# A change to a kernel

A Trainium2 kernel in raw Bass. Each change is traced through the code before it is run; then its result is given, and at the end why.

## The inputs

From the reference program:

~~~python
kernel_name = 'mk_gps_d2_gnn_r8_0c73e1'
~~~

The reference program's inputs, by name, type and shape:

~~~text
x: float32 [6250, 256]
src: int32 [200000]
dst: int32 [200000]
L0_gnn_W: float32 [256, 64]
L0_gnn_b: float32 [64]
L0_gnn_a_src: float32 [4, 64]
L0_gnn_a_dst: float32 [4, 64]
L0_mix_w_qkv: float32 [768, 256, 5]
L0_mix_bn_gamma: float32 [768]
L0_mix_bn_beta: float32 [768]
L0_mix_w_dw: float32 [768, 1, 5]
L0_mix_w_pw: float32 [768, 32, 1]
L0_mix_w_res: float32 [256, 512, 1]
L0_mix_b_res: float32 [256]
L0_ffn_Wg: float32 [256, 8]
L0_ffn_bg: float32 [8]
L0_ffn_bias: float32 [8]
L0_ffn_W1: float32 [8, 256, 512]
L0_ffn_b1: float32 [8, 512]
L0_ffn_W2: float32 [8, 512, 256]
L0_ffn_b2: float32 [8, 256]
L1_gnn_W: float32 [256, 256]
L1_gnn_attn_fc: float32 [4, 128]
L1_gnn_ln_gamma: float32 [256]
L1_gnn_ln_beta: float32 [256]
L1_gnn_ffn_w: float32 [256, 256]
L1_gnn_ffn_b: float32 [256]
L1_mix_Wqkv: float32 [256, 768]
L1_mix_Wproj: float32 [256, 256]
L1_mix_bproj: float32 [256]
L1_mix_ln_g: float32 [256]
L1_mix_ln_b: float32 [256]
L1_mix_Wg1: float32 [256, 64]
L1_mix_bg1: float32 [64]
L1_mix_Wg2: float32 [64, 256]
L1_mix_bg2: float32 [256]
L1_ffn_Wr: float32 [256, 8]
L1_ffn_br: float32 [8]
L1_ffn_W1: float32 [8, 256, 256]
L1_ffn_b1: float32 [8, 256]
L1_ffn_g1: float32 [8, 256]
L1_ffn_be1: float32 [8, 256]
L1_ffn_m1: float32 [8, 256]
L1_ffn_v1: float32 [8, 256]
L1_ffn_W2: float32 [8, 256, 256]
L1_ffn_b2: float32 [8, 256]
L1_ffn_g2: float32 [8, 256]
L1_ffn_be2: float32 [8, 256]
L1_ffn_m2: float32 [8, 256]
L1_ffn_v2: float32 [8, 256]
L1_ffn_Wo: float32 [8, 256, 256]
L1_ffn_bo: float32 [8, 256]
~~~

## The kernel

This version passes the check below. Parts that the changes do not touch are left out, as marked.

~~~python
import math
import numpy as np
import concourse.bass as bass
from concourse import mybir
from contextlib import ExitStack, contextmanager
F32 = mybir.dt.float32
BF16 = mybir.dt.bfloat16
I32 = mybir.dt.int32
U32 = mybir.dt.uint32
ALU = mybir.AluOpType
ACT = mybir.ActivationFunctionType
AX = mybir.AxisListType
ds = bass.ds
P = 128
N = 6250
# ... lines 16 to 21 left out
KT = 8
STEP_RING = 4
SPREAD_RING = 2
# ... lines 25 to 27 left out
D = 256
NTP = NT + NT % 2
NPAD = NTP * P
HALF2 = NTP // 2
AW = 260
# ... lines 33 to 39 left out
class Chain:
    def __init__(self, eng, sem, per=0, turn=None):
        self.eng, self.sem, self.n, self.per, self.turn = eng, sem, 0, per, turn
# ... lines 43 to 46 left out
    def wait(self):
        if self.turn is None:
            self.eng.wait_ge(self.sem, self.n)
        else:
# ... lines 51 to 65 stand in the diff
    link(nc.vector.tensor_reduce(peaks[:, 4:5], peaks[:, 0:4], AX.X, ALU.max))
    link(nc.vector.tensor_scalar(peaks[:, 4:5], peaks[:, 4:5], 1.0 / LOWER, 0.95, ALU.mult, ALU.add))
    link(nc.vector.tensor_scalar(g.passes[:, :], peaks[0:1, 4:5], 1.0, float(MOST_PASSES), ALU.max, ALU.min))
def stage_constants(nc, g, ctx):
    def sb(name, shape, dt=F32):
        return ctx.enter_context(nc.sbuf_tensor(name, shape, dt))
# ... lines 72 to 74 left out
    g.before = sb("before", [P, P])
# ... lines 76 to 79 left out
    with stage(nc) as own:
        made = own.enter_context(semaphore(nc, "iotas_made"))
        chain = own.enter_context(semaphore(nc, "const_chain"))
        with nc.Block() as block:
            @block.gpsimd
            def _(pool):
                nc.gpsimd.iota(g.iota_row[:, :], pattern=[[1, P]], base=0, channel_multiplier=0,
                               allow_small_or_imprecise_dtypes=True).then_inc(made, 1)
                nc.gpsimd.iota(g.lane[:, :], pattern=[[0, 1]], base=0, channel_multiplier=1,
                               allow_small_or_imprecise_dtypes=True).then_inc(made, 1)
                nc.gpsimd.memset(g.ones[:, :], 1.0).then_inc(made, 1)
            @block.vector
            def _(dve):
                dve.wait_ge(made, 3)
                nc.vector.tensor_scalar(g.ident[:, :], g.iota_row[:, :], g.lane[:, :], None, ALU.is_equal)
                nc.vector.tensor_scalar(g.ident_h[:, :], g.iota_row[:, :], g.lane[:, :], None, ALU.is_equal)
                nc.vector.memset(g.never[:, :], -BIG)
                nc.vector.tensor_scalar(g.before[:, :], g.iota_row[:, :], g.lane[:, :], None, ALU.is_gt)
# ... lines 98 to 104 left out
def stage_sort(nc, g, x, src, dst, ctx, slots_in):
    def sbp(name, shape, dt=F32):
        return ctx.enter_context(nc.sbuf_tensor(name, shape, dt))
# ... lines 108 to 127 left out
    with stage(nc) as own:
        def sb(name, shape, dt=F32):
            return own.enter_context(nc.sbuf_tensor(name, shape, dt))
        def sem(name):
            return own.enter_context(semaphore(nc, name))
# ... lines 133 to 140 left out
        zero = sb("zero", [P, NT])
# ... lines 142 to 153 left out
        ps = own.enter_context(nc.psum_tensor("ps_keys", [P, 4, 512], F32))
# ... lines 155 to 159 left out
        cleared, loaded, iotas, counted = sem("last_cleared"), sem("edges_loaded"), sem("sort_iotas"), sem("blocks_counted")
        sums, ends, ends_t, past_ready, blocks_of = sem("count_sums"), sem("ends_made"), sem("ends_turned"), sem("past_ready"), sem("pair_blocks")
        chain, signed = sem("sort_chain"), sem("lane_signed")
# ... lines 163 to 169 left out
        at = [0, 0]
# ... lines 171 to 320 left out
                def finish(h):
                    phase[h] += 1
                    dve.sem_inc(done[h], 1)
# ... lines 324 to 410 left out
        def sb(name, shape, dt=F32):
            return own.enter_context(nc.sbuf_tensor(name + tag, shape, dt))
        def sem(name):
            return own.enter_context(semaphore(nc, name + tag))
        got = sb("got", [P, STEP_RING, KT, width])
        st_idx = sb("st_idx", [P, STEP_RING, KT], I32)
        spread = sb("spread", [P, SPREAD_RING, KT * P], BF16)
# ... lines 418 to 428 left out
        weights = ps_w[:, 0:KT * 4].rearrange("p (k c) -> p k c", c=4)
# ... lines 430 to 437 left out
        summed, added, chain, cleared = sem("summed"), sem("added"), sem("z_chain"), sem("acc_cleared")
# ... lines 439 to 441 left out
        block = own.enter_context(nc.Block())
# ... lines 443 to 480 left out
            def load(turn, r, first):
                i = turn * STEP_RING + r
                if not (first and r < SPREAD_RING):
                    sp.wait_ge(hot_t_ready, i - (SPREAD_RING - 1))
                sp.dma_start(spread[:, r % SPREAD_RING, :], row_list[ds(i, 1), :].to_broadcast([P, KT * P])).then_inc(spread_in[r % SPREAD_RING], 16)
# ... lines 486 to 655 left out
def stage_lower(nc, g, tag, acc):
    with stage(nc) as own:
        low = own.enter_context(nc.sbuf_tensor("low" + tag, [P, NT, 4], F32))
        chain = own.enter_context(semaphore(nc, "lower_chain" + tag))
        with nc.Block() as block:
            @block.vector
            def _(dve):
                link = Chain(dve, chain)
                sums = acc[:, :].rearrange("p (t w) -> p t w", w=AW)[:, 0:NT, 256:AW]
                bounds = g.rows[:, :].rearrange("p (t c) -> p t c", c=8)[:, 0:NT, 4:8]
                link(nc.vector.tensor_scalar(low[:, :, :], sums, LEAST, LOWER, ALU.is_lt, ALU.mult))
                nc.vector.tensor_tensor(bounds, bounds, low[:, :, :], ALU.subtract)
def aggregate_passes(nc, g, tag, table, width, shared, acc, top, guest):
    _, passes = nc.values_load_multi_w_load_instructions(g.passes[0:1, 0:1], min_val=1, max_val=MOST_PASSES)
    with nc.Fori(0, passes[0]):
        stage_aggregate(nc, g, tag, table, width, shared, g.rows, g.row_list, acc, top, guest)
# ... lines 672 to 711 stand in the diff
    M = 6
    PART = 10
    wq, gam, bet, bd, wr, br = mix.wq, mix.gam, mix.bet, mix.bd, mix.wr, mix.br
    with stage(nc) as own:
        def sb(name, shape, dt=F32):
            return own.enter_context(nc.sbuf_tensor(name, shape, dt))
        def sem(name):
            return own.enter_context(semaphore(nc, name))
        def pb(name, shape):
            return own.enter_context(nc.psum_tensor(name, shape, F32))
        wl = sb("wl", [P, 2, 72])
        wt = sb("wt", [64, 256])
# ... lines 724 to 726 left out
        bias = sb("bias_bc", [P, 72])
# ... lines 728 to 745 left out
        row = sb("row0", [P, NTP, 72])
# ... lines 747 to 752 left out
        loaded, chain, prepared, biased = sem("w0_loaded"), sem("f0_chain"), sem("w0_prepared"), sem("b0_ready")
# ... lines 754 to 758 left out
        rooted, logged, tail, wide = sem("n0_rooted"), sem("n0_logged"), sem("log_in"), sem("b_wide_ready")
        xs_ready, turned, staged = sem("xs_ready"), sem("xs_turned"), sem("xs_staged")
        rowed, row_ready, rows_done, written, factors = sem("row_mm"), sem("row_ready"), sem("rows_done"), sem("row_out"), sem("factors")
# ... lines 762 to 822 left out
            def _(pool):
                nc.gpsimd.memset(bd[:, :, :], 0.0).then_inc(bd0, 1)
                pool.wait_ge(maxes, 1)
                nc.gpsimd.partition_all_reduce(allmax[:, :], colmax[:, :], P, bass.bass_isa.ReduceOp.max).then_inc(reduced, 1)
# ... lines 827 to 1001 left out
class BallMix:
# ... lines 1003 to 1006 left out
    def __init__(self, nc, g, mix):
        self.nc, self.g, self.mix = nc, g, mix
    def enter(self, own):
        nc = self.nc
        def sb(name, shape, dt=F32):
            return own.enter_context(nc.sbuf_tensor(name, shape, dt))
        def sem(name):
            return own.enter_context(semaphore(nc, name))
# ... lines 1015 to 1028 left out
        self.eps = sb("mix_eps", [P, 1])
        self.log_eps = sb("mix_log_eps", [P, 1])
        self.banks = own.enter_context(nc.psum_tensor("ps_mix", [P, 3, 512], F32))
# ... lines 1032 to 1037 left out
        self.chain, self.logged, self.based = sem("mix_chain"), sem("mix_logged"), sem("mix_based")
# ... lines 1039 to 1044 left out
    def load(self, sp, turn, r):
        if r == 0 and self.has(turn):
            if self.later_than(turn, 1):
                sp.wait_ge(self.h_made, turn * 2)
            sp.dma_start(self.xin[:, :, :], self.mix.f_t[ds(turn, 1), :, :, :].rearrange("o p c n -> (o p) c n")).then_inc(self.x_in, 16)
    def tensor(self, pe, turn, r):
        nc, A, B, C = self.nc, self.banks[:, 0, :], self.banks[:, 1, :], self.banks[:, 2, :]
# ... lines 1052 to 1190 left out
def stage_l0_join(nc, g, x, mix, acc):
# ... lines 1192 to 1194 left out
    with stage(nc) as own:
        def sem(name):
            return own.enter_context(semaphore(nc, name))
        def sb(name, shape):
            return own.enter_context(nc.sbuf_tensor(name, shape, F32))
# ... lines 1200 to 1204 left out
        f3, f3r, n4, th, chain = sem("f3"), sem("f3r"), sem("n4"), sem("th"), sem("fx_chain")
        ft_ready, sq, edge, back, told = sem("ft_ready"), sem("ft_sq"), sem("x_edge"), sem("x_back"), sem("x_told")
        with nc.Block() as block:
            @block.sync
            def _(sp):
                half = NT // 2
                sp.dma_start(x2[:, 0:half, :], x[0:half * P, :].rearrange("(t p) d -> p t d", p=P)).then_inc(back, 16)
                sp.dma_start(x2[:, half:NT - 1, :], x[half * P:(NT - 1) * P, :].rearrange("(t p) d -> p t d", p=P)).then_inc(back, 16)
                sp.wait_ge(edge, 1)
                sp.dma_start(x2[0:LAST, NT - 1, :], x[(NT - 1) * P:N, :]).then_inc(back, 16)
# ... lines 1215 to 1246 left out
            def _(act):
# ... lines 1248 to 1254 left out
                nc.scalar.activation(s4[:, :], s4[:, :], ACT.Sqrt).then_inc(th, 1)
                act.wait_ge(th, 1)
                nc.scalar.activation(s3[:, :], s4[:, :], ACT.Tanh).then_inc(th, 1)
SUP = 7
SW = SUP * P
HW = SW // 2
# ... lines 1261 to 1267 stand in the diff
    with stage(nc) as own:
        def sb(name, shape, dt=F32):
            return own.enter_context(nc.sbuf_tensor(name + tag, shape, dt))
        def sem(name):
            return own.enter_context(semaphore(nc, name + tag))
        def pb(name, shape):
            return own.enter_context(nc.psum_tensor(name + tag, shape, F32))
        wl = sb("wl", [P, 2, width])
        bias = sb("bias_bc", [P, width])
        fill(own, wl, bias)
        xs = sb("xs", [P, 2, D])
        st = sb("st", [P, 2, 2, P])
        row = sb("row", [P, 2, width])
# ... lines 1281 to 1287 stand in the diff
                def _(sp):
                    side(sp)
            @block.scalar
            def _(act):
                def stage(turn, r, first):
                    i = turn * 2 + r
                    act.wait_ge(turned, i + 1)
                    if not first:
                        act.wait_ge(rowed, i - 1)
# ... lines 1297 to 1299 left out
                stage(0, 0, True)
                stage(0, 1, True)
# ... lines 1302 to 1307 stand in the diff
                    i = turn * 2 + r
                    pool.wait_ge(staged, i + 1)
                    nc.gpsimd.tensor_copy(g.xt[:, :, ds(i * P, P)], st[:, r, :, :]).then_inc(kept, 1)
                if keep_xt:
# ... lines 1312 to 1344 left out
            def _(dve):
                def norm(turn, r, first):
# ... lines 1347 to 1349 left out
                    nc.vector.tensor_scalar(xs[:, r, :], source(i),
                                            g.mean[:, ds(i, 1)], g.rstd[:, ds(i, 1)], ALU.subtract, ALU.mult).then_inc(xs_ready, 1)
                def finish(turn, r, first):
                    i = turn * 2 + r
                    dve.wait_ge(rowed, i + 1)
                    if out is None:
# ... lines 1356 to 1362 stand in the diff
                def both(turn, first, last=False):
                    for r in range(2):
                        if not last:
                            norm(turn + 1, r, False)
                        finish(turn, r, first)
                norm(0, 0, True)
                norm(0, 1, True)
                both(0, True)
# ... lines 1371 to 1377 stand in the diff
    with nc.allow_non_contiguous_dma(reason="columns of weights"), nc.Block() as block:
        @block.sync
        def _(sp):
            for to, of in pairs:
                sp.dma_start(to, of).then_inc(loaded, 16)
# ... lines 1383 to 1390 stand in the diff
                    nc.vector.memset(bias[:, :], 0.0)
                    return
                dve.wait_ge(loaded, 16 * (len(pairs) + len(parts)))
                link(nc.vector.tensor_copy(bias[:, :], parts[0][:, :]))
                for part in parts[1:]:
                    link(nc.vector.tensor_tensor(bias[:, :], bias[:, :], part[:, :], ALU.add))
def stage_softmax8(nc, g, comb):
    with stage(nc) as own:
        m = own.enter_context(nc.sbuf_tensor("m_soft", [P, NTP], F32))
        chain = own.enter_context(semaphore(nc, "soft_chain"))
        dif, exped = own.enter_context(semaphore(nc, "soft_dif")), own.enter_context(semaphore(nc, "soft_exp"))
        lg = comb[:, :].rearrange("p (t e) -> p t e", e=8)
        wide = m[:, :].unsqueeze(2).to_broadcast([P, NTP, 8])
# ... lines 1404 to 1414 left out
            def _(act):
                act.wait_ge(dif, 1)
                nc.scalar.activation(lg, lg, ACT.Exp).then_inc(exped, 1)
SLOT_TILES = -(-((2 * N + EXPERTS * (P - 1)) // P) // 4) * 4
WIDE_E = 512
def stage_route(nc, g, comb):
    with stage(nc) as own:
        def sb(name, shape, dt=F32):
            return own.enter_context(nc.sbuf_tensor(name, shape, dt))
        def sem(name):
            return own.enter_context(semaphore(nc, name))
# ... lines 1426 to 1429 left out
        at = sb("at8", [P, NTP])
        member = sb("member8", [P, NTP, 8])
        cum = sb("cum8", [P, NTP, 8])
        zero = sb("zero50", [P, NTP])
# ... lines 1434 to 1444 left out
        chain, dif, exped, iotas, counted = sem("top_chain"), sem("top_dif"), sem("top_exp"), sem("route_iota"), sem("counted8")
# ... lines 1446 to 1451 left out
            def _(pool):
                nc.gpsimd.iota(tile_no[:, :], pattern=[[1, SLOT_TILES]], base=0, channel_multiplier=0,
                               allow_small_or_imprecise_dtypes=True).then_inc(iotas, 1)
            @block.scalar
            def _(act):
                act.wait_ge(dif, 1)
                nc.scalar.activation(m[1], m[1], ACT.Exp).then_inc(exped, 1)
# ... lines 1459 to 1519 left out
        def sem(name):
            return own.enter_context(semaphore(nc, name))
# ... lines 1522 to 1525 left out
        ready, weights = sem("row_to_send"), sem("expert_weights_in")
# ... lines 1527 to 1569 left out
def stage_experts(nc, g, slots_in, y_rows):
# ... lines 1571 to 1573 left out
    with stage(nc) as own:
        def sb(name, shape, dt=F32):
            return own.enter_context(nc.sbuf_tensor(name, shape, dt))
        def sem(name):
            return own.enter_context(semaphore(nc, name))
# ... lines 1579 to 1582 left out
        xt = sb("xt_e", [P, 2, 2, P])
# ... lines 1584 to 1587 left out
        loaded = [sem(f"x_in{r}") for r in range(RING)]
# ... lines 1589 to 1612 left out
        with nc.Block() as block:
# ... lines 1614 to 1697 left out
            def _(dve):
                def bias(turn, r, new, first):
# ... lines 1700 to 1704 left out
                    nc.vector.tensor_tensor(h[:, r % 2, :], ps_h[:, r % 2, :],
                                            g.b1s[:, :, :].rearrange("p a n -> p (a n)")[:, ds(e * WIDE_E, WIDE_E)], ALU.add).then_inc(h_ready, 1)
                def keep_y(turn, r, new, first):
# ... lines 1708 to 1710 left out
                    if not first:
                        dve.wait_ge(out[r], turn * 16)
# ... lines 1713 to 1719 stand in the diff
        got = own.enter_context(nc.sbuf_tensor("got_y", [P, 2, 2, SUP, D], F32))
        added, used = sem("y_added"), sem("y_used")
        stats = own.enter_context(nc.sbuf_tensor("stats_2", [P, NTP, 6], F32))
        sd = own.enter_context(nc.sbuf_tensor("sd_2", [P, NTP], F32))
        counted, chain, spread, rooted = sem("stat_got_2"), sem("stat_chain_2"), sem("spread_2"), sem("rooted_2")
        back = [sem("y_back0"), sem("y_back1")]
        with nc.Block() as block:
            @block.sync
            def _(sp):
                def load(s):
# ... lines 1730 to 1732 left out
                    for k in range(2):
                        at = k * NPAD + s * SW
                        sp.dma_start(got[:, s % 2, k, 0:whole, :], y_rows[at:at + whole * P, :].rearrange("(t p) d -> p t d", p=P))\
                            .then_inc(back[s % 2], 16)
                        if whole < SUP:
                            sp.dma_start(got[0:LAST, s % 2, k, whole, :], y_rows[at + whole * P:at + whole * P + LAST, :]).then_inc(back[s % 2], 16)
                load(0)
# ... lines 1740 to 1745 stand in the diff
                    act.wait_ge(spread, k + 1)
                    nc.scalar.activation(sd[:, :], sd[:, :], ACT.Sqrt).then_inc(rooted, 1)
            @block.vector
            def _(dve):
# ... lines 1750 to 1777 left out
                nc.vector.tensor_scalar(sd[:, :], g.var[:, :], 1e-5, None, ALU.add).then_inc(spread, 1)
                dve.wait_ge(rooted, 1)
                link(nc.vector.reciprocal(g.rstd[:, :], sd[:, :]))
                link(nc.vector.tensor_tensor(sd[:, :], g.rstd[:, :], g.rstd[:, :], ALU.mult))
                link(nc.vector.tensor_tensor(sd[:, :], sd[:, :], g.var[:, :], ALU.mult))
# ... lines 1783 to 1822 stand in the diff
                    last.then_inc(made, 1)
                pe.wait_ge(wide, 2)
                for c in range(2):
                    last = nc.tensor.matmul(psb[:, 0:64], bet_w[:, c, :], g1[:, c, :], start=(c == 0), stop=(c == 1))
# ... lines 1827 to 1845 stand in the diff
            return own.enter_context(semaphore(nc, name))
        raw = sb("w_raw", [P, 2, D])
        gam = sb("gam_f", [P, 2])
        bet = sb("bet_f", [P, 2])
        bet_w = sb("bet_wide_f", [P, 2, P])
        bb = sb("b_bc_f", [P, D])
        psb = own.enter_context(nc.psum_tensor("ps_bf", [P, 512], F32))
        loaded, biased, wide = sem("f_loaded"), sem("f_biased"), sem("f_spread")
        with nc.allow_non_contiguous_dma(reason="columns of weights"), nc.Block() as block:
            @block.sync
            def _(sp):
                sp.dma_start(raw[:, :, :], w.rearrange("(c p) n -> p c n", p=P)).then_inc(loaded, 16)
                sp.dma_start(gam[:, :], gamma.rearrange("(c p) -> p c", p=P)).then_inc(loaded, 16)
                sp.dma_start(bet[:, :], beta.rearrange("(c p) -> p c", p=P)).then_inc(loaded, 16)
                sp.dma_start(bb[:, :], b.rearrange("(o n) -> o n", o=1).to_broadcast([P, D])).then_inc(loaded, 16)
                sp.wait_ge(loaded, 64)
            @block.tensor
            def _(pe):
                pe.wait_ge(loaded, 64)
                pe.wait_ge(wide, 2)
# ... lines 1866 to 1873 stand in the diff
                    nc.vector.tensor_scalar(wl[:, c, :], raw[:, c, :], gam[:, c:c + 1], None, ALU.mult)
# ... lines 1875 to 1881 stand in the diff
        def sb(name, shape, dt=F32):
            return own.enter_context(nc.sbuf_tensor(name, shape, dt))
        def sem(name):
# ... lines 1885 to 1893 stand in the diff
        colmax = sb("colmax_2", [P, 8])
        allmax = sb("allmax_2", [P, 8])
        ps_x = pb("ps_x_2", [P, 2, 512])
        ps_r = pb("ps_r_2", [P, 2, 512])
        xs_ready, turned, staged = sem("xs_ready_2"), sem("xs_turned_2"), sem("xs_staged_2")
        rowed, row_ready, row_read = sem("row_mm_2"), sem("row_ready_2"), sem("row_read_2")
        written = [sem(f"row_out{r}_2") for r in range(ROWS)]
        reduced, maxes, chain = sem("max_reduced_2"), sem("run_max_2"), sem("turn_chain_2")
# ... lines 1902 to 1951 left out
            def _(pool):
                pool.wait_ge(maxes, 1)
                nc.gpsimd.partition_all_reduce(allmax[:, :], colmax[:, :], P, bass.bass_isa.ReduceOp.max).then_inc(reduced, 1)
# ... lines 1955 to 1994 left out
        def sb(name, shape, dt=F32):
            return own.enter_context(nc.sbuf_tensor(name, shape, dt))
        def sem(name):
            return own.enter_context(semaphore(nc, name))
# ... lines 1999 to 2003 left out
        psb = own.enter_context(nc.psum_tensor("ps_kb", [P, 512], F32))
        loaded, made, seen, wide, spread = sem("mix_loaded"), sem("k_made"), sem("k_seen"), sem("k_wide"), sem("k_spread")
        chain, gelued, biased, kept, masked, lowered = sem("k_chain"), sem("gelued"), sem("x_biased"), sem("mix_kept"), sem("masked"), sem("k_lowered")
        with nc.allow_non_contiguous_dma(reason="row of bias"), nc.Block() as block:
# ... lines 2008 to 2023 left out
            def _(act):
                nc.scalar.activation(hg[:, :], hg[:, :], ACT.Gelu).then_inc(gelued, 1)
# ... lines 2026 to 2065 left out
class GateMix:
# ... lines 2067 to 2070 left out
    def __init__(self, nc, g, mix):
        self.nc, self.g, self.mix = nc, g, mix
    def enter(self, own):
        nc = self.nc
        def sb(name, shape, dt=F32):
            return own.enter_context(nc.sbuf_tensor(name, shape, dt))
        def sem(name):
            return own.enter_context(semaphore(nc, name))
# ... lines 2079 to 2089 left out
        self.banks = own.enter_context(nc.psum_tensor("ps_gate_mix", [P, 4, 512], F32))
# ... lines 2091 to 2105 left out
    def out_tile(self, turn, r, behind=0):
# ... lines 2107 to 2115 left out
        nc, mix = self.nc, self.mix
# ... lines 2117 to 2148 left out
        nc, mix, bank, h = self.nc, self.mix, self.banks, r // 2
# ... lines 2150 to 2233 left out
        nc, mix, bank = self.nc, self.mix, self.banks
# ... lines 2235 to 2262 left out
        def sb(name, shape, dt=F32):
            return own.enter_context(nc.sbuf_tensor(name, shape, dt))
        def sem(name):
            return own.enter_context(semaphore(nc, name))
# ... lines 2267 to 2272 left out
        chain, peak, reduced, low, exped = sem("l1m_chain"), sem("peak"), sem("peak_all"), sem("ex_in"), sem("ex_out")
# ... lines 2274 to 2276 left out
            def _(sp):
                for s in range(SUPS):
                    if s >= 2:
                        sp.wait_ge(wh_used, s - 1)
                    sp.dma_start(wh[:, s % 2, :, :], table[s * SW:(s + 1) * SW, 0:D].rearrange("(t p) d -> p t d", p=P)).then_inc(wh_in[s % 2], 16)
            @block.gpsimd
            def _(pool):
                pool.wait_ge(peak, 1)
                nc.gpsimd.partition_all_reduce(ga[:, :], gm[:, :], P, bass.bass_isa.ReduceOp.max).then_inc(reduced, 1)
            @block.scalar
            def _(act):
                act.wait_ge(low, 1)
                nc.scalar.activation(ex[:, :, :], ex[:, :, :], ACT.Exp).then_inc(exped, 1)
# ... lines 2290 to 2311 left out
        def sb(name, shape):
            return own.enter_context(nc.sbuf_tensor(name, shape, F32))
        def sem(name):
            return own.enter_context(semaphore(nc, name))
        self.ws = sb("ws_f", [P, 2, 3, 2, D])
        self.par_in = sb("par_in", [P, 2, 5, EXPERTS * 2])
        self.bias = sb("bo_f", [P, EXPERTS * D])
        self.w_in = [sem("wf_even_in"), sem("wf_odd_in")]
        self.p_in, self.b_in = sem("bn_in"), sem("bo_in")
    def load(self, sp, pair, par):
        for k in range(3):
            for c in range(2):
                sp.dma_start(self.ws[:, par, k, c, :], self.views[k][ds((pair * 2 + par) * 2 + c, 1), :, :].rearrange("o p n -> (o p) n"))\
                  .then_inc(self.w_in[par], 16)
    def first(self, sp):
        self.load(sp, 0, 0)
        with self.nc.allow_non_contiguous_dma(reason="channel columns"):
# ... lines 2329 to 2337 left out
        def sb(name, shape, dt=F32):
            return own.enter_context(nc.sbuf_tensor(name, shape, dt))
        def sem(name):
            return own.enter_context(semaphore(nc, name))
# ... lines 2342 to 2349 left out
        root, ready, chain = sem("bnf_root"), sem("bnf_ready"), sem("bnf_chain")
        biased, saved = sem("x_biased_f"), sem("saved")
# ... lines 2352 to 2477 left out
def build_all(nc, A, out):
# ... lines 2479 to 2483 left out
    slots_in = nc.dram_tensor("slots_in", [SLOT_TILES * P, D + 1], F32).ap()
    y_rows = nc.dram_tensor("y_rows", [2 * NPAD + SLOT_TILES * P, D], F32).ap()
    table1 = nc.dram_tensor("table1", [NPAD, AW], F32).ap()
    with ExitStack() as ctx:
# ... lines 2488 to 2490 left out
        g.rows = ctx.enter_context(nc.sbuf_tensor("rows", [P, NTP * 8], F32))
        g.top = ctx.enter_context(nc.sbuf_tensor("top", [P, KT, 4], F32))
        g.x = ctx.enter_context(nc.sbuf_tensor("x_res", [P, NTP, D], F32))
        g.mean = ctx.enter_context(nc.sbuf_tensor("ln_mean", [P, NTP], F32))
        g.rstd = ctx.enter_context(nc.sbuf_tensor("ln_rstd", [P, NTP], F32))
        g.var = ctx.enter_context(nc.sbuf_tensor("ln_var", [P, NTP], F32))
        stage_sort(nc, g, A["x"], A["src"], A["dst"], ctx, slots_in)
        with ExitStack() as mid:
# ... lines 2499 to 2504 left out
            with ExitStack() as own:
                g.xt = own.enter_context(nc.sbuf_tensor("xt0", [P, 2, NPAD], F32))
                stage_ln_stats(nc, g, "_0")
                stage_l0_tables(nc, g, (A["L0_gnn_W"], A["L0_gnn_W_t"], A["L0_gnn_b"], A["L0_gnn_a_src_t"], A["L0_gnn_a_dst_t"]), table0, mix,
                                (A["L0_mix_w_qkv_t"], A["L0_mix_bn_gamma"], A["L0_mix_bn_beta"], A["L0_mix_w_dw_mid"],
                                 A["L0_mix_w_pw_t"], A["L0_mix_w_res_t"], A["L0_mix_b_res"]))
            with ExitStack() as own:
# ... lines 2512 to 2535 stand in the diff
            mix = Space()
            mix.f_t, mix.x_t, mix.h_t = ball_rows, x_rows, hidden_rows
# ... lines 2538 to 2565 stand in the diff
            stage_softmax8(nc, g, comb)
            stage_ffn(nc, g, comb, ffn, out)
# ... lines 2568 to 2593 left out
~~~

## The check

Each version is built for the chip and then run in the instruction-level simulator with its race detector on. The run must end, and the outputs must be finite and agree with the reference within bounds. A version can fail by a data race, a semaphore race, a deadlock, NaN or inf, wrong values, a read of memory that it has not written, or a refusal by the build. The simulator fills memory that was never written with NaN and refuses most reads of bytes that still belong to an earlier tile.

## Change 1, to the kernel above

~~~diff
--- before.py
+++ after.py
@@ -51,15 +51,24 @@
             self.eng.wait_ge(self.sem, self.turn * self.per + self.n)
     def end(self):
         assert self.turn is None or self.n == self.per, (self.n, self.per)
+held = []
 @contextmanager
 def semaphore(nc, name):
     handle = nc.alloc_semaphore(name)
-    yield handle
-    nc.clear_and_free_semaphores([handle])
+    if held:
+        held[-1].append(handle)
+        yield handle
+    else:
+        yield handle
+        nc.clear_and_free_semaphores([handle])
 @contextmanager
 def stage(nc):
     with ExitStack() as own:
         own.callback(nc.all_engine_barrier)
+        def clear_all():
+            nc.clear_and_free_semaphores(held.pop())
+        held.append([])
+        own.callback(clear_all)
         yield own
 def count_passes(nc, g, link, peaks):
     link(nc.vector.tensor_tensor(peaks[:, 0:4], peaks[:, 0:4], peaks[:, 4:8], ALU.add))
@@ -672,40 +681,52 @@
         stage_lower(nc, g, tag, acc)
 LIM = 0.9999899864196777
 ATANH_LIM = 0.5 * math.log((1.0 + LIM) / (1.0 - LIM))
-def stage_ln_stats(nc, g, tag, eps=1e-5, source=None):
-    if source is None:
-        def source(i):
-            return g.x[:, ds(i, 1), :].rearrange("p t d -> p (t d)")
-    assert NTP % 10 == 0
+class LnStats:
+    def __init__(self, nc, g, own, tag, eps=1e-5, source=None):
+        self.nc, self.g, self.eps = nc, g, eps
+        if source is None:
+            def source(i):
+                return g.x[:, ds(i, 1), :].rearrange("p t d -> p (t d)")
+        self.source = source
+        self.stats = own.enter_context(nc.sbuf_tensor("stats" + tag, [P, NTP * 6], F32))
+        self.sd = own.enter_context(nc.sbuf_tensor("sd" + tag, [P, NTP], F32))
+        self.got, self.spread, self.chain, self.rooted = (
+            own.enter_context(semaphore(nc, name + tag)) for name in ("stat_got", "spread", "stat_chain", "rooted"))
+    def tile(self, i):
+        self.nc.vector.bn_stats(self.stats[:, ds(i * 6, 6)], self.source(i)).then_inc(self.got, 1)
+    def vector(self, dve):
+        with dve.Fori(0, NTP // 10) as turn:
+            for r in range(10):
+                self.tile(turn * 10 + r)
+        self.finish(dve)
+    def finish(self, dve):
+        nc, g, sd = self.nc, self.g, self.sd
+        dve.wait_ge(self.got, NTP)
+        half = self.stats[:, :].rearrange("p (t c) -> p t c", c=6)
+        link = Chain(dve, self.chain)
+        link(nc.vector.tensor_tensor(g.mean[:, :], half[:, :, 1], half[:, :, 4], ALU.add))
+        link(nc.vector.tensor_scalar(g.mean[:, :], g.mean[:, :], 0.5, None, ALU.mult))
+        link(nc.vector.tensor_tensor(sd[:, :], half[:, :, 1], g.mean[:, :], ALU.subtract))
+        link(nc.vector.tensor_tensor(sd[:, :], sd[:, :], sd[:, :], ALU.mult))
+        link(nc.vector.tensor_tensor(g.var[:, :], half[:, :, 2], half[:, :, 5], ALU.add))
+        link(nc.vector.scalar_tensor_tensor(g.var[:, :], g.var[:, :], 1.0 / D, sd[:, :], ALU.mult, ALU.add))
+        nc.vector.tensor_scalar(sd[:, :], g.var[:, :], self.eps, None, ALU.add).then_inc(self.spread, 1)
+        dve.wait_ge(self.rooted, 1)
+        nc.vector.reciprocal(g.rstd[:, :], sd[:, :])
+    def scalar(self, act):
+        act.wait_ge(self.spread, 1)
+        self.nc.scalar.activation(self.sd[:, :], self.sd[:, :], ACT.Sqrt).then_inc(self.rooted, 1)
+assert NTP % 10 == 0
+def stage_ln_stats(nc, g, tag):
     with stage(nc) as own:
-        def sem(name):
-            return own.enter_context(semaphore(nc, name + tag))
-        stats = own.enter_context(nc.sbuf_tensor("stats" + tag, [P, NTP * 6], F32))
-        sd = own.enter_context(nc.sbuf_tensor("sd" + tag, [P, NTP], F32))
-        got, spread, chain, rooted = sem("stat_got"), sem("spread"), sem("stat_chain"), sem("rooted")
+        stats = LnStats(nc, g, own, tag)
         with nc.Block() as block:
             @block.vector
             def _(dve):
-                with dve.Fori(0, NTP // 10) as turn:
-                    for r in range(10):
-                        i = turn * 10 + r
-                        nc.vector.bn_stats(stats[:, ds(i * 6, 6)], source(i)).then_inc(got, 1)
-                dve.wait_ge(got, NTP)
-                half = stats[:, :].rearrange("p (t c) -> p t c", c=6)
-                link = Chain(dve, chain)
-                link(nc.vector.tensor_tensor(g.mean[:, :], half[:, :, 1], half[:, :, 4], ALU.add))
-                link(nc.vector.tensor_scalar(g.mean[:, :], g.mean[:, :], 0.5, None, ALU.mult))
-                link(nc.vector.tensor_tensor(sd[:, :], half[:, :, 1], g.mean[:, :], ALU.subtract))
-                link(nc.vector.tensor_tensor(sd[:, :], sd[:, :], sd[:, :], ALU.mult))
-                link(nc.vector.tensor_tensor(g.var[:, :], half[:, :, 2], half[:, :, 5], ALU.add))
-                link(nc.vector.scalar_tensor_tensor(g.var[:, :], g.var[:, :], 1.0 / D, sd[:, :], ALU.mult, ALU.add))
-                nc.vector.tensor_scalar(sd[:, :], g.var[:, :], eps, None, ALU.add).then_inc(spread, 1)
-                dve.wait_ge(rooted, 1)
-                nc.vector.reciprocal(g.rstd[:, :], sd[:, :])
+                stats.vector(dve)
             @block.scalar
             def _(act):
-                act.wait_ge(spread, 1)
-                nc.scalar.activation(sd[:, :], sd[:, :], ACT.Sqrt).then_inc(rooted, 1)
+                stats.scalar(act)
 def stage_l0_tables(nc, g, gnn, table, mix, branch):
     w, w_t, b, a_src, a_dst = gnn
     w_qkv, bn_g, bn_b, w_dw, w_pw, w_res, b_res = branch
@@ -1261,7 +1282,7 @@
 SUPS = NT // SUP
 EXPERTS = 8
 assert SUPS * SUP == NT and HW <= 512
-def stage_turn(nc, g, tag, fill, width, out=None, source=None, keep_xt=True, side=None):
+def stage_turn(nc, g, tag, fill, width, out=None, source=None, keep_xt=True, side=None, next_norm=None):
     if source is None:
         def source(i):
             return g.x[:, ds(i, 1), :].rearrange("p t d -> p (t d)")
@@ -1281,7 +1302,9 @@
         ps_x = pb("ps_x", [P, 2, 512])
         ps_r = pb("ps_r", [P, 2, 512])
         xs_ready, turned, staged, kept = sem("xs_ready"), sem("xs_turned"), sem("xs_staged"), sem("xt_kept")
-        rowed, row_ready = sem("row_mm"), sem("row_ready")
+        rowed, row_ready, x_new = sem("row_mm"), sem("row_ready"), sem("x_new")
+        if next_norm is not None:
+            stats = LnStats(nc, g, own, next_norm)
         with nc.Block() as block:
             if side is not None:
                 @block.sync
@@ -1302,6 +1325,8 @@
                 with act.Fori(1, HALF2) as turn:
                     stage(turn, 0, False)
                     stage(turn, 1, False)
+                if next_norm is not None:
+                    stats.scalar(act)
             @block.gpsimd
             def _(pool):
                 def keep(turn, r):
@@ -1356,7 +1381,10 @@
                         nc.vector.tensor_tensor(row[:, r, :], ps_r[:, r, 0:width], bias[:, :], ALU.add).then_inc(row_ready, 1)
                         dve.wait_ge(row_ready, i + 1)
                         xr = g.x[:, ds(i, 1), :].rearrange("p t d -> p (t d)")
-                        nc.vector.scalar_tensor_tensor(xr, row[:, r, :], 0.0, xr, ALU.max, ALU.add)
+                        nc.vector.scalar_tensor_tensor(xr, row[:, r, :], 0.0, xr, ALU.max, ALU.add).then_inc(x_new, 1)
+                        if next_norm is not None and not (first and r == 0):
+                            dve.wait_ge(x_new, i)
+                            stats.tile(i - 1)
                         return
                     nc.vector.tensor_tensor(out[:, ds(i * width, width)], ps_r[:, r, 0:width], bias[:, :],
                                             ALU.add).then_inc(row_ready, 1)
@@ -1371,7 +1399,12 @@
                 with dve.Fori(1, HALF2 - 1) as turn:
                     both(turn, False)
                 both(HALF2 - 1, False, last=True)
-def load_wide(nc, own, tag, pairs, biases=(), bias=None):
+                if next_norm is not None:
+                    dve.wait_ge(x_new, NTP)
+                    stats.tile(NTP - 1)
+                    dve.wait_ge(xs_ready, NTP)
+                    stats.finish(dve)
+def load_wide(nc, own, tag, pairs, biases=(), bias=None, stats=None):
     loaded = own.enter_context(semaphore(nc, "wide_loaded" + tag))
     chain = own.enter_context(semaphore(nc, "wide_chain" + tag))
     parts = [own.enter_context(nc.sbuf_tensor(f"wide_part{k}" + tag, [P, b.shape[0]], F32)) for k, b in enumerate(biases)]
@@ -1383,8 +1416,14 @@
             for to, of in zip(parts, biases):
                 sp.dma_start(to[:, :], of.rearrange("(o n) -> o n", o=1).to_broadcast([P, of.shape[0]])).then_inc(loaded, 16)
             sp.wait_ge(loaded, 16 * (len(pairs) + len(parts)))
+        if stats is not None:
+            @block.scalar
+            def _(act):
+                stats.scalar(act)
         @block.vector
         def _(dve):
+            if stats is not None:
+                stats.vector(dve)
             if bias is not None:
                 link = Chain(dve, chain)
                 if not parts:
@@ -1713,7 +1752,7 @@
                     nc.vector.tensor_tensor(y[:, r, :], ps_y[:, r % 2, 0:D],
                                             g.b2s[:, :, :].rearrange("p a n -> p (a n)")[:, ds(e * D, D)], ALU.add).then_inc(y_kept, 1)
                 all_turns(dve, [(2, bias), (0, keep_y)])
-def stage_collect(nc, g, y_rows):
+def stage_collect(nc, g, y_rows, weights):
     with stage(nc) as own:
         def sem(name):
             return own.enter_context(semaphore(nc, name))
@@ -1740,6 +1779,10 @@
                 load(1)
                 for s in range(2, SUPS):
                     load(s)
+                weights.load(sp)
+            @block.gpsimd
+            def _(pool):
+                weights.blank()
             @block.scalar
             def _(act):
                 for k in range(2):
@@ -1783,40 +1826,46 @@
                 nc.vector.tensor_scalar(sd[:, :], sd[:, :], 1e-5, None, ALU.add).then_inc(spread, 1)
                 dve.wait_ge(rooted, 2)
                 nc.vector.reciprocal(g.var[:, :], sd[:, :])
-def fill_l1(nc, w, w_t, attn, gamma, beta, wg1, bg1):
-    def fill(own, wl, bias):
-        def sb(name, shape, dt=F32):
-            return own.enter_context(nc.sbuf_tensor(name, shape, dt))
-        def sem(name):
-            return own.enter_context(semaphore(nc, name))
-        wt = sb("wt1", [P, 2, 256])
-        a = sb("a1", [P, 2, 8])
-        gam = sb("gam1", [P, 2])
-        bet = sb("bet1", [P, 2])
-        bet_w = sb("bet_wide1", [P, 2, P])
-        g1 = sb("g1raw", [P, 2, 64])
-        bg = sb("bg1_bc", [P, 64])
+class TableWeights:
+    def __init__(self, nc, own, w, w_t, attn, gamma, beta, wg1, bg1):
+        self.nc, self.of = nc, (w, w_t, attn, gamma, beta, wg1, bg1)
+        def sb(name, shape):
+            return own.enter_context(nc.sbuf_tensor(name, shape, F32))
+        self.wl = sb("wl_2", [P, 2, D + 72])
+        self.bias = sb("bias_bc_2", [P, D + 72])
+        self.wt = sb("wt1", [P, 2, 256])
+        self.a = sb("a1", [P, 2, 8])
+        self.gam = sb("gam1", [P, 2])
+        self.bet = sb("bet1", [P, 2])
+        self.g1 = sb("g1raw", [P, 2, 64])
+        self.bg = sb("bg1_bc", [P, 64])
+        self.zero, self.loaded = own.enter_context(semaphore(nc, "a1_zero")), own.enter_context(semaphore(nc, "l1_loaded"))
+    def blank(self):
+        self.nc.gpsimd.memset(self.a[:, :, :], 0.0).then_inc(self.zero, 1)
+    def load(self, sp):
+        w, w_t, attn, gamma, beta, wg1, bg1 = self.of
+        with self.nc.allow_non_contiguous_dma(reason="columns of weights"):
+            sp.dma_start(self.wl[:, :, 0:D], w.rearrange("(c p) n -> p c n", p=P)).then_inc(self.loaded, 16)
+            sp.dma_start(self.wt[:, :, :], w_t.rearrange("(c p) n -> p c n", p=P)).then_inc(self.loaded, 16)
+            sp.dma_start(self.g1[:, :, :], wg1.rearrange("(c p) n -> p c n", p=P)).then_inc(self.loaded, 16)
+            sp.dma_start(self.gam[:, :], gamma.rearrange("(c p) -> p c", p=P)).then_inc(self.loaded, 16)
+            sp.dma_start(self.bet[:, :], beta.rearrange("(c p) -> p c", p=P)).then_inc(self.loaded, 16)
+            sp.dma_start(self.bg[:, :], bg1.rearrange("(o n) -> o n", o=1).to_broadcast([P, 64])).then_inc(self.loaded, 16)
+            sp.wait_ge(self.zero, 1)
+            for h in range(4):
+                at = 64 * (h % 2)
+                sp.dma_start(self.a[at:at + 64, h // 2, h:h + 1], attn[h:h + 1, 64:128].rearrange("o d -> d o")).then_inc(self.loaded, 16)
+                sp.dma_start(self.a[at:at + 64, h // 2, 4 + h:5 + h], attn[h:h + 1, 0:64].rearrange("o d -> d o")).then_inc(self.loaded, 16)
+            sp.wait_ge(self.loaded, 16 * 14)
+    def fold(self, own):
+        nc, wl, bias, a, wt, g1 = self.nc, self.wl, self.bias, self.a, self.wt, self.g1
+        bet_w = own.enter_context(nc.sbuf_tensor("bet_wide1", [P, 2, P], F32))
         psa = own.enter_context(nc.psum_tensor("ps_a1", [P, 2, 512], F32))
         psb = own.enter_context(nc.psum_tensor("ps_b1", [P, 512], F32))
-        zero, loaded, made, biased, wide = sem("a1_zero"), sem("l1_loaded"), sem("a1_made"), sem("b1_made"), sem("bet_spread")
-        with nc.allow_non_contiguous_dma(reason="columns of weights"), nc.Block() as block:
-            @block.sync
-            def _(sp):
-                sp.dma_start(wl[:, :, 0:D], w.rearrange("(c p) n -> p c n", p=P)).then_inc(loaded, 16)
-                sp.dma_start(wt[:, :, :], w_t.rearrange("(c p) n -> p c n", p=P)).then_inc(loaded, 16)
-                sp.dma_start(g1[:, :, :], wg1.rearrange("(c p) n -> p c n", p=P)).then_inc(loaded, 16)
-                sp.dma_start(gam[:, :], gamma.rearrange("(c p) -> p c", p=P)).then_inc(loaded, 16)
-                sp.dma_start(bet[:, :], beta.rearrange("(c p) -> p c", p=P)).then_inc(loaded, 16)
-                sp.dma_start(bg[:, :], bg1.rearrange("(o n) -> o n", o=1).to_broadcast([P, 64])).then_inc(loaded, 16)
-                sp.wait_ge(zero, 1)
-                for h in range(4):
-                    at = 64 * (h % 2)
-                    sp.dma_start(a[at:at + 64, h // 2, h:h + 1], attn[h:h + 1, 64:128].rearrange("o d -> d o")).then_inc(loaded, 16)
-                    sp.dma_start(a[at:at + 64, h // 2, 4 + h:5 + h], attn[h:h + 1, 0:64].rearrange("o d -> d o")).then_inc(loaded, 16)
-                sp.wait_ge(loaded, 16 * 14)
+        made, biased, wide = (own.enter_context(semaphore(nc, name)) for name in ("a1_made", "b1_made", "bet_spread"))
+        with nc.Block() as block:
             @block.tensor
             def _(pe):
-                pe.wait_ge(loaded, 16 * 14)
                 for c in range(2):
                     for j in range(2):
                         last = nc.tensor.matmul(psa[:, c, 0:8], wt[:, j, c * P:(c + 1) * P], a[:, j, :], start=(j == 0), stop=(j == 1))
@@ -1827,19 +1876,17 @@
                 last.then_inc(biased, 1)
             @block.vector
             def _(dve):
-                nc.vector.memset(a[:, :, :], 0.0).then_inc(zero, 1)
+                for c in range(2):
+                    nc.vector.tensor_copy(bet_w[:, c, :], self.bet[:, c:c + 1].to_broadcast([P, P])).then_inc(wide, 1)
+                    nc.vector.tensor_scalar(wl[:, c, 264:328], g1[:, c, :], self.gam[:, c:c + 1], None, ALU.mult)
                 nc.vector.memset(bias[:, 0:264], 0.0)
-                dve.wait_ge(loaded, 16 * 14)
-                for c in range(2):
-                    nc.vector.tensor_copy(bet_w[:, c, :], bet[:, c:c + 1].to_broadcast([P, P])).then_inc(wide, 1)
-                    nc.vector.tensor_scalar(wl[:, c, 264:328], g1[:, c, :], gam[:, c:c + 1], None, ALU.mult)
                 dve.wait_ge(made, 2)
                 nc.vector.tensor_copy(wl[:, :, D:264], psa[:, :, 0:8])
                 dve.wait_ge(biased, 1)
-                nc.vector.tensor_tensor(bias[:, 264:328], psb[:, 0:64], bg[:, :], ALU.add)
-    return fill
-def fill_folded(nc, gamma, beta, w, b):
+                nc.vector.tensor_tensor(bias[:, 264:328], psb[:, 0:64], self.bg[:, :], ALU.add)
+def fill_folded(nc, gamma, beta, w, b, stats_of):
     def fill(own, wl, bias):
+        stats = stats_of(own)
         def sb(name, shape, dt=F32):
             return own.enter_context(nc.sbuf_tensor(name, shape, dt))
         def sem(name):
@@ -1866,8 +1913,12 @@
                 for c in range(2):
                     last = nc.tensor.matmul(psb[:, 0:D], bet_w[:, c, :], raw[:, c, :], start=(c == 0), stop=(c == 1))
                 last.then_inc(biased, 1)
+            @block.scalar
+            def _(act):
+                stats.scalar(act)
             @block.vector
             def _(dve):
+                stats.vector(dve)
                 dve.wait_ge(loaded, 64)
                 for c in range(2):
                     nc.vector.tensor_copy(bet_w[:, c, :], bet[:, c:c + 1].to_broadcast([P, P])).then_inc(wide, 1)
@@ -1875,7 +1926,7 @@
                 dve.wait_ge(biased, 1)
                 nc.vector.tensor_tensor(bias[:, :], psb[:, 0:D], bb[:, :], ALU.add)
     return fill
-def stage_l1_tables(nc, g, fill, table, hg, rstd2):
+def stage_l1_tables(nc, g, weights, table, hg, rstd2):
     W = D + 72
     XS, ROWS = 3, 4
     with stage(nc) as own:
@@ -1885,9 +1936,8 @@
             return own.enter_context(semaphore(nc, name))
         def pb(name, shape):
             return own.enter_context(nc.psum_tensor(name, shape, F32))
-        wl = sb("wl_2", [P, 2, W])
-        bias = sb("bias_bc_2", [P, W])
-        fill(own, wl, bias)
+        wl, bias = weights.wl, weights.bias
+        weights.fold(own)
         xs = sb("xs_2", [P, XS, D])
         row = sb("row_2", [P, ROWS, W])
         score = sb("score_2", [P, NTP, 8])
@@ -2512,24 +2562,6 @@
                 acc = own.enter_context(nc.sbuf_tensor("acc0", [P, NTP * AW], F32))
                 aggregate_passes(nc, g, "_0", table0, 68, True, acc, g.top, BallMix(nc, g, mix))
                 stage_l0_join(nc, g, A["x"], mix, acc)
-        with ExitStack() as own:
-            g.w1s = own.enter_context(nc.sbuf_tensor("w1s", [P, EXPERTS * 2, WIDE_E], F32))
-            g.w2s = own.enter_context(nc.sbuf_tensor("w2s", [P, EXPERTS * 4, D], F32))
-            g.b1s = own.enter_context(nc.sbuf_tensor("b1s", [P, EXPERTS, WIDE_E], F32))
-            g.b2s = own.enter_context(nc.sbuf_tensor("b2s", [P, EXPERTS, D], F32))
-            g.share = own.enter_context(nc.sbuf_tensor("share", [P, 2, NTP], F32))
-            g.slot = own.enter_context(nc.sbuf_tensor("slot", [P, 2, NTP], U32))
-            g.tile_expert = own.enter_context(nc.sbuf_tensor("tile_expert", [1, SLOT_TILES], I32))
-            comb = own.enter_context(nc.sbuf_tensor("comb0", [P, NTP * 8], F32))
-            stage_ln_stats(nc, g, "_1")
-            def fill(own, wl, bias):
-                load_wide(nc, own, "_1", [(wl[:, :, :], A["L0_ffn_Wg"].rearrange("(c p) n -> p c n", p=P))],
-                          [A["L0_ffn_bg"], A["L0_ffn_bias"]], bias)
-            stage_turn(nc, g, "_1", fill, 8, out=comb, keep_xt=False)
-            stage_route(nc, g, comb)
-            stage_send(nc, g, A["L0_ffn_W1"], A["L0_ffn_b1"], A["L0_ffn_W2"], A["L0_ffn_b2"], slots_in)
-            stage_experts(nc, g, slots_in, y_rows)
-            stage_collect(nc, g, y_rows)
         with ExitStack() as mid:
             def sbm(name, shape):
                 return mid.enter_context(nc.sbuf_tensor(name, shape, F32))
@@ -2538,28 +2570,46 @@
             mix.w_qkv, mix.wq_t, mix.k_low = A["L1_mix_Wqkv"], A["L1_mix_Wq_t"], k_low
             mix.w_proj, mix.wg2, mix.bg2 = A["L1_mix_Wproj"], A["L1_mix_Wg2"], A["L1_mix_bg2"]
             mix.wkv, mix.wqt, mix.small, mix.mask = sbm("wkv", [P, 2, 512]), sbm("wqt", [P, 2, D]), sbm("wg2", [65, D]), sbm("head_mask", [P, P])
-            with ExitStack() as own:
-                g.xt = own.enter_context(nc.sbuf_tensor("xt2", [P, 2, NPAD], F32))
-                hg = own.enter_context(nc.sbuf_tensor("hg", [P, NTP * 64], F32))
-                stage_l1_tables(nc, g, fill_l1(nc, A["L1_gnn_W"], A["L1_gnn_W_t"], A["L1_gnn_attn_fc"], A["L1_mix_ln_g"], A["L1_mix_ln_b"],
-                                               A["L1_mix_Wg1"], A["L1_mix_bg1"]), table1, hg, g.var)
-                stage_l1_peaks(nc, g, mix, hg, A["L1_mix_Wqkv"], A["L1_mix_Wq_t"], A["L1_mix_bproj"])
+            with ExitStack() as early:
+                weights = TableWeights(nc, early, A["L1_gnn_W"], A["L1_gnn_W_t"], A["L1_gnn_attn_fc"], A["L1_mix_ln_g"], A["L1_mix_ln_b"],
+                                       A["L1_mix_Wg1"], A["L1_mix_bg1"])
+                with ExitStack() as own:
+                    g.w1s = own.enter_context(nc.sbuf_tensor("w1s", [P, EXPERTS * 2, WIDE_E], F32))
+                    g.w2s = own.enter_context(nc.sbuf_tensor("w2s", [P, EXPERTS * 4, D], F32))
+                    g.b1s = own.enter_context(nc.sbuf_tensor("b1s", [P, EXPERTS, WIDE_E], F32))
+                    g.b2s = own.enter_context(nc.sbuf_tensor("b2s", [P, EXPERTS, D], F32))
+                    g.share = own.enter_context(nc.sbuf_tensor("share", [P, 2, NTP], F32))
+                    g.slot = own.enter_context(nc.sbuf_tensor("slot", [P, 2, NTP], U32))
+                    g.tile_expert = own.enter_context(nc.sbuf_tensor("tile_expert", [1, SLOT_TILES], I32))
+                    comb = own.enter_context(nc.sbuf_tensor("comb0", [P, NTP * 8], F32))
+                    def fill(own, wl, bias):
+                        load_wide(nc, own, "_1", [(wl[:, :, :], A["L0_ffn_Wg"].rearrange("(c p) n -> p c n", p=P))],
+                                  [A["L0_ffn_bg"], A["L0_ffn_bias"]], bias, stats=LnStats(nc, g, own, "_1"))
+                    stage_turn(nc, g, "_1", fill, 8, out=comb, keep_xt=False)
+                    stage_route(nc, g, comb)
+                    stage_send(nc, g, A["L0_ffn_W1"], A["L0_ffn_b1"], A["L0_ffn_W2"], A["L0_ffn_b2"], slots_in)
+                    stage_experts(nc, g, slots_in, y_rows)
+                    stage_collect(nc, g, y_rows, weights)
+                with ExitStack() as own:
+                    g.xt = own.enter_context(nc.sbuf_tensor("xt2", [P, 2, NPAD], F32))
+                    hg = own.enter_context(nc.sbuf_tensor("hg", [P, NTP * 64], F32))
+                    stage_l1_tables(nc, g, weights, table1, hg, g.var)
+                    stage_l1_peaks(nc, g, mix, hg, A["L1_mix_Wqkv"], A["L1_mix_Wq_t"], A["L1_mix_bproj"])
             with ExitStack() as own:
                 acc = own.enter_context(nc.sbuf_tensor("acc1", [P, NTP * AW], F32))
                 def new_row(i):
                     return acc[:, ds(i * AW, D)]
                 aggregate_passes(nc, g, "_1", table1, AW, False, acc, g.top, GateMix(nc, g, mix))
                 stage_l1_messages(nc, g, acc, g.top, table1)
-                stage_ln_stats(nc, g, "_3", source=new_row)
-                stage_turn(nc, g, "_3", fill_folded(nc, A["L1_gnn_ln_gamma"], A["L1_gnn_ln_beta"], A["L1_gnn_ffn_w"], A["L1_gnn_ffn_b"]), D,
-                           source=new_row, keep_xt=False)
+                stage_turn(nc, g, "_3", fill_folded(nc, A["L1_gnn_ln_gamma"], A["L1_gnn_ln_beta"], A["L1_gnn_ffn_w"], A["L1_gnn_ffn_b"],
+                                                    lambda own: LnStats(nc, g, own, "_3", source=new_row)), D,
+                           source=new_row, keep_xt=False, next_norm="_4")
         with ExitStack() as own:
             g.xt = own.enter_context(nc.sbuf_tensor("xt3", [P, 2, NPAD], F32))
             comb = own.enter_context(nc.sbuf_tensor("comb1", [P, NTP * 8], F32))
             ffn = FfnInputs(nc, own, A["L1_ffn_W1"], A["L1_ffn_W2"], A["L1_ffn_Wo"],
                             [A["L1_ffn_" + k] for k in ("b1", "g1", "be1", "m1", "v1")],
                             [A["L1_ffn_" + k] for k in ("b2", "g2", "be2", "m2", "v2")], A["L1_ffn_bo"])
-            stage_ln_stats(nc, g, "_4")
             def fill(own, wl, bias):
                 load_wide(nc, own, "_4", [(wl[:, :, :], A["L1_ffn_Wr"].rearrange("(c p) n -> p c n", p=P))], [A["L1_ffn_br"]], bias)
             stage_turn(nc, g, "_4", fill, 8, out=comb, side=ffn.first)
~~~

### Trace

1. The hunks, in order.
 - `semaphore`/`stage`: new `held` list. Inside a stage, handles are cleared together by `clear_all`; outside one, singly as before.
 - `LnStats` replaces the body of `stage_ln_stats`: `stats`, `sd`, and semaphores `stat_got`, `spread`, `stat_chain`, `rooted`.
 - `stage_turn`: `next_norm`, semaphore `x_new`, and statistics of the new `g.x` inside `finish`.
 - `load_wide` and `fill_folded`: run `LnStats` in their block on the Vector and Scalar queues.
 - `stage_collect`: `weights.load(sp)` and a gpsimd block with `weights.blank()`.
 - `fill_l1` becomes `TableWeights`, with `fold`. `stage_l1_tables` takes `wl`, `bias` from it.
 - `build_all`: `mid` and `early` are now open around the FFN stages; `_1`, `_3`, `_4` statistics stages are gone.

2. Does the batch clear come before the closing barrier? `own.callback(nc.all_engine_barrier)` is registered first and `own.callback(clear_all)` second. The stack unwinds last-in first, so every tensor and block closes, then `clear_all`, then the barrier. Earlier, each handle was cleared in that same interval. `held.append([])` precedes the `yield`, so each handle taken in the stage is in the list. Within `aggregate_passes` the clear and barrier are emitted once in the loop body and run on each pass. More handles do not become live, because they were already held by `own` until its end.

3. Does moving `_1` statistics into `load_wide` keep the inputs ready? `stats.vector` runs `Fori(0, NTP // 10)`: NT = 49, NTP = 50, five turns of ten, i = 0..49, columns 0..299 of `stats_1`. `got` reaches 50 and `wait_ge(self.got, NTP)` asks 50. The chain then forms mean and var. `spread` goes to 1, ACT takes the root in place and sets `rooted` to 1, and the Vector engine waits before `reciprocal`. The writer of `g.x` lies in the earlier stage, behind its barrier. ACT and DVE alternate on `sd` through those two semaphores.

4. `reciprocal(g.rstd)` carries no increment. Could `norm(0, 0, True)` read it stale? The Trainium skill's Vector page warns that the pipeline drain does not make a same-engine read-after-write safe. Here the write is in the fill's block and the read is in the next block. That boundary also carries `fill_folded`'s `bias` write, an unsignalled Vector write that another block consumes, and its `wl` write, read by PE. The kernel therefore relies on the block's end for completion. In `fill_folded` the instructions after `stats.vector` touch `bet_w`, `wl` and `bias`, never `g.rstd`. In `load_wide` they touch `bias`. No early reader exists inside either block.

5. `finish` with `next_norm="_4"`, by hand.
 - i = 0: the residual update sets `x_new` to 1; `first and r == 0` skips the statistics.
 - i = 1: update gives 2 eventually; `wait_ge(x_new, 1)`, then `tile(0)`.
 - turn 12, r = 0: i = 24, wait 24, `tile(23)`, columns 138..143.
 - turn 24, r = 1: i = 49, wait 49, `tile(48)`.
 - tail: wait 50, `tile(49)`.
 That is 49 + 1 = 50 increments of `got`, matching `finish`. Only the Vector queue increments `x_new`, which the PSUM page describes as strict FIFO, so `x_new >= i` means tiles 0..i-1 are written.

6. Can `stats.finish` overwrite `g.mean` or `g.rstd` while `norm` still reads them? Each norm increments `xs_ready`: two before the loop, then two per turn except the last, 2 + 24*2 = 50. `dve.wait_ge(xs_ready, NTP)` stands before `stats.finish(dve)`. Closed by that line. The source of the `_3` norm is `acc`, so updated `g.x` tiles are not its inputs either. ACT reaches `stats.scalar` after its turns and waits only on `spread`; those turns depend on PE and the norms, all issued earlier on the Vector queue, so no cycle arises.

7. Names: `_3` makes `stats_3` and `stat_got_3`; the nested `_4` makes `stats_4`. No `_4` statistics stage remains. `_2` names `wl_2` and `bias_bc_2` moved rather than doubled. New `stats_1` does not meet `stats_2` in `stage_collect`.

8. `TableWeights.load`: six plain DMAs, then `wait_ge(zero, 1)`, then 4*2 = 8 more; 14*16 = 224 = `16 * 14`. The memset now runs on GpSimd into SBUF, which is legal, and needs no other wait. The DMA page demands the full count, and SP waits it at the end of the block. Thus `wl[:, :, 0:D]`, `wt`, `a`, `g1`, `gam`, `bet`, `bg` are landed before the stage closes. PE's removed `wait_ge(loaded, 16 * 14)` is replaced by that wait plus the stage barrier.

9. `fold`: PE forms `psa` for c = 0, 1, `made` = 2; the Vector engine has meanwhile incremented `wide` twice without waiting on PE. PE passes `wait_ge(wide, 2)`, writes `psb`, sets `biased`. The copy from `psa` follows `made >= 2`, and `psb` lies in another bank. Columns of `wl`: 0..255 by DMA, 256..263 from `psa`, 264..327 from `g1`. `bias` is covered by 0..263 and 264..327. No undefined read.

10. Space. The FFN stages gain 4096 + 2048 + 1024 + 512 = 7680 bytes from `mid` and 2624 + 1312 + 2048 + 64 + 8 + 8 + 512 + 256 = 6832 from the weights, 14512 per partition. Printed residents: `w1s` 32768, `w2s` 32768, `b1s` 16384, `b2s` 8192, `g.x` 51200, `got_y` 28672, small ones near 8000. With the growth this is about 192500, against roughly 208 KiB (212992). The left-out persistent tensors keep the total from being exact; over the printed ones alone the margin is about 20 KB. In `_3` the extra 2800 bytes sit beside `acc` 52000 and `g.x` 51200.

11. Lifetime of `early`. It is entered after `mid` and left after `stage_l1_peaks`, before `acc1`, so stack order holds. Its two semaphores are made with `held` empty, so they survive `stage_collect`, and are cleared at its exit after `stage_l1_peaks`' barrier; all their waits are behind. What of a new owner of these numbers in `stage_aggregate`? No explicit barrier follows this clear, unlike `clear_all`. Whether the numbers are handed out at once, and whether the clear or the loop's entry synchronizes, is not printed, and the Trainium skill does not say. This stays a possible semaphore race, not a shown one.

12. Moving `mid` earlier only assigns Python fields and allocates four tensors; `mix` of layer 0 has had its last use at `stage_l0_join`. `g.var` from `stage_collect` still reaches `stage_l1_tables` unchanged.

13. The counts and orders of the new accesses agree. The riskiest new access is the rewrite of `g.mean`/`g.rstd` at the tail of `_3`, closed by `dve.wait_ge(xs_ready, NTP)`. The remaining doubts are the unbarriered clear at the end of `early`, then space. The forecast is that the version passes, with a semaphore race as the likeliest failure.

Verdict before the run: it passes the check (chance of passing: 60 in 100).

### Result

The version failed with a semaphore race.

~~~text
SemaphoreRace: Activation (I-13184) increments semaphore 100:idx_staged_1 from 0 to 1 but is not ordered after Pool (I-12686), which cleared it: on hardware the increment may land before that and be discarded.
~~~

## Trying a fix

Step 11 found this. Pool's I-12686 is likely the unbarriered clear of `a1_zero` or `l1_loaded` at the exit of `early`; semaphore 100 then goes to `idx_staged_1`, which Activation's I-13184 raises from 0 to 1. A barrier or a chain of waits must separate the two.

~~~diff
--- before.py
+++ after.py
@@ -2572,4 +2572,5 @@
             mix.wkv, mix.wqt, mix.small, mix.mask = sbm("wkv", [P, 2, 512]), sbm("wqt", [P, 2, D]), sbm("wg2", [65, D]), sbm("head_mask", [P, P])
             with ExitStack() as early:
+                early.callback(nc.all_engine_barrier)
                 weights = TableWeights(nc, early, A["L1_gnn_W"], A["L1_gnn_W_t"], A["L1_gnn_attn_fc"], A["L1_mix_ln_g"], A["L1_mix_ln_b"],
                                        A["L1_mix_Wg1"], A["L1_mix_bg1"])
~~~

The callback is registered first, so it runs last: both semaphores of `early` are cleared and freed, then every engine meets the barrier before `aggregate_passes`. The barrier of `stage_l1_peaks` already orders the clears after all uses. No count or space total changes. What remains is a second fault that the first one hid, most likely in the new `_3` tail with `next_norm`, whose counts were recounted as 50 in steps 5 and 6. Chance of passing: 85 in 100.

The patched version passed the check.

The run confirms that a barrier behind the two clears is enough for the check; the patched version was not run on a chip. The patch cures the fault and keeps the whole change, at the cost of one all-engine wait before `aggregate_passes`. That `stage_l1_peaks` ends in a barrier rests on left-out lines. The second fault that the forecast allowed for in the `_3` tail did not show.

## Why change 1 failed

The deciding rule, from the message: the first increment by a number's new owner must be ordered after the clear made for the old one. Before the change, `fill_l1` took both handles on its stage's `own`, so that stage's `all_engine_barrier` followed their clear. After it, `early` clears and frees them with no barrier behind, and a semaphore of the next aggregation can take a freed number. The patched version differs by one barrier at that place and passes, which bears out that Pool's clear in the message is the one at the exit of `early`. On a chip, engines run unsynchronized, as the Trainium skill's architecture page says, so the increment could land first and be lost; a later wait could then hang.

The trace in hindsight. Step 11 met the fault and did not settle it. It wrote "No explicit barrier follows this clear, unlike `clear_all`", then left it "possible" because reuse of the numbers was not printed. Step 13 ranked it as a remaining doubt and forecast a pass, though it named a semaphore race as the likeliest failure. The printed code pointed to a failure, though the lines of `stage_aggregate` that take the number are left out: `clear_and_free_semaphores`, by its name, frees the number as well as clearing it, `stage` puts a barrier behind its own clears, and `early` is the one printed owner of handles that closes as a plain `ExitStack` just before new semaphores are taken.

Step 2 judged only handles taken inside a stage and did not follow the `else` branch to its users; step 11 did so.

The space estimate in step 10 and the counts in steps 5 and 6 met no fault in either run.

To carry over. When a change moves semaphores to another scope, check that something, a barrier or a chain of waits, still orders the first increment by whoever may take the number next after their clear-and-free.
